# A change to a kernel

A Trainium2 kernel in raw Bass. Each change is traced through the code before it is run; then its result is given, and at the end why.

## The inputs

From the reference program:

~~~python
kernel_name = 'mk_gnn_preln_d4_gnn_r32_a97d9e'
~~~

The reference program's inputs, by name, type and shape:

~~~text
x: float32 [50000, 128]
src: int32 [50000]
dst: int32 [50000]
edge_attr_128: float32 [50000, 128]
edge_attr_32: float32 [50000, 32]
edge_type_8: int32 [50000]
L0_gnn_W1: float32 [256, 128]
L0_gnn_b1: float32 [128]
L0_gnn_W2: float32 [128, 128]
L0_gnn_b2: float32 [128]
L1_gnn_Wk: float32 [128, 128]
L1_gnn_bk: float32 [128]
L1_gnn_Wv: float32 [128, 128]
L1_gnn_bv: float32 [128]
L1_gnn_Wo: float32 [128, 128]
L1_gnn_bo: float32 [128]
L1_gnn_bn1_g: float32 [128]
L1_gnn_bn1_b: float32 [128]
L1_gnn_W1: float32 [256, 128]
L1_gnn_b1: float32 [256]
L1_gnn_W2: float32 [128, 256]
L1_gnn_b2: float32 [128]
L1_gnn_bn2_g: float32 [128]
L1_gnn_bn2_b: float32 [128]
L2_gnn_W_node: float32 [128, 128]
L2_gnn_W_center_node: float32 [128, 128]
L2_gnn_W_concat_node: float32 [256, 128]
L2_gnn_W_edge: float32 [32, 128]
L2_gnn_ln_weight: float32 [128]
L2_gnn_ln_bias: float32 [128]
L3_gnn_weight: float32 [8, 128, 128]
L3_gnn_bias: float32 [128]
~~~

## The kernel

This version passes the check below. Parts that the changes do not touch are left out, as marked.

~~~python
from contextlib import ExitStack
import numpy as np
import concourse.bass as bass
from concourse import mybir
ALU = mybir.AluOpType
ACT = mybir.ActivationFunctionType
F32 = mybir.dt.float32
BF16 = mybir.dt.bfloat16
I32 = mybir.dt.int32
SP = mybir.EngineType.SP
AX = mybir.AxisListType
ACT_ENGINE = mybir.EngineType.Activation
P = 128
D = 128
TILES = 4
# ... lines 16 to 21 left out
SLOPE = (1.0 / 8.0 + 1.0 / 3.0) / 2.0
FAR = float(1 << 22)
LOW = 1e30
HALVES = 2
HALF = ROWS // HALVES
RUN_COLS = D + 2
# ... lines 28 to 61 left out
def live(j, steps):
    return not isinstance(j, int) or 0 <= j < steps
def begun(j):
    return not isinstance(j, int) or j >= 0
def moved(j, u, dmas=1):
    return (j - u % SLOTS) * (16 * dmas // SLOTS) + 16 * dmas
def all_moved(steps, u, dmas=1):
    return len(range(u, steps, SLOTS)) * 16 * dmas
def at(slots, u):
    return slots[u % len(slots)]
# ... lines 72 to 94 left out
def starts_of(nc, k, i, col, n, engine=SP):
# ... lines 96 to 121 left out
    def made(self, name, shape, n=2, dt=F32):
        return self.slots(n, name, shape, dt), self.sem(name + "_ready")
# ... lines 124 to 130 left out
class Norm:
# ... lines 132 to 139 left out
    def moments_of(self, dve, x, i, u):
        for t in range(TILES):
            last = dve.bn_stats(at(self.stats, u)[:, t, :], x[:, t, :])
        last.then_inc(self.stats_done, 1)
        dve.wait_ge(self.stats_done, i + 1)
        if begun(i - 4):
            dve.wait_ge(self.shift_done, i - 3)
        dve.sem_inc(self.turn, 1)
        for t in range(TILES):
            last = dve.bn_aggr(at(self.moments, u)[:, t, :], at(self.stats, u)[:, t, :])
        last.then_inc(self.moments_done, 1)
# ... lines 151 to 170 left out
    def apply(self, act, out, x, func, i, u):
        act.wait_ge(self.shift_done, i + 1)
        for t in range(TILES):
            last = act.activation(out[:, t, :], x[:, t, :], func, bias=at(self.shift, u)[:, t:t + 1],
                                  scale=at(self.rstd, u)[:, t:t + 1])
        return last
class Kept:
    def __init__(self, nc, ctx, size):
        def tile(name, shape, dt=F32):
            return ctx.enter_context(nc.sbuf_tensor(name, shape, dt))
        self.ident = tile("ident", [D, D])
# ... lines 182 to 207 left out
        self.b2_rep = tile("b2_rep", [P, TILES, D])
# ... lines 209 to 242 left out
def prepare(nc, size, a, scratch, out, k):
    S = size.steps
    with Phase(nc, "prep") as ph:
# ... lines 246 to 316 left out
        def _(sp):
# ... lines 318 to 336 left out
            for tile, src in ((k.b2_rep, a["L0_b2"]), (k.ln_w_rep, a["L2_ln_w"]), (k.ln_b_rep, a["L2_ln_b"]),
# ... lines 338 to 368 left out
        def _(pool):
            pool.memset(k.zero[:, :], 0.0).then_inc(zero_ready, 1)
            pool.memset(k.ident[:, :], 0.0).then_inc(consts, 1)
            pool.wait_ge(consts, 1)
            pool.affine_select(out=k.ident[:, :], in_=k.ident[:, :], compare_op=ALU.not_equal, fill=1.0, base=0,
# ... lines 374 to 389 left out
        def _(pe):
            pe.wait_ge(consts, 11)
            pe.wait_ge(lasts_ready, 1)
            pe.transpose(ps_a[0:32, 1, 0:S], totals[:, 0, :], k.ident[0:S, 0:S])
            pe.transpose(ps_a[0:32, 2, 0:S], totals[:, 1, :], k.ident[0:S, 0:S]).then_inc(lasts_turned, 1)
            pe.wait_ge(fronts_ready, 1)
            pe.transpose(ps_b[0:S, 0, 0:32], carried[:, 0, 0:S], k.ident[0:32, 0:32])
            pe.transpose(ps_b[0:S, 1, 0:32], carried[:, 1, 0:S], k.ident[0:32, 0:32]).then_inc(fronts_turned, 1)
            pe.wait_ge(lists_ready, 1)
            for t in range(TILES):
                pe.transpose(ps_a[:, t, 0:S], inv_deg[:, t * P:(t + 1) * P], k.ident[0:S, 0:S])
                pe.transpose(ps_c[:, t, 0:S], first_at[:, t * P:(t + 1) * P], k.ident[0:S, 0:S])
                pe.transpose(ps_e[:, t, 0:S], place_last[:, t * P:(t + 1) * P], k.ident[0:S, 0:S])
                pe.transpose(ps_f[:, t, 0:S], run_slot[:, t * P:(t + 1) * P], k.ident[0:S, 0:S])
                last_one = pe.transpose(ps_g[:, t, 0:S], tail[:, t * P:(t + 1) * P], k.ident[0:S, 0:S])
# ... lines 405 to 412 left out
        def _(dve):
# ... lines 414 to 477 left out
            for h in range(HALVES):
                half = slice(h * HALF, (h + 1) * HALF)
                dve.tensor_scalar(run_slot[:, half], runs[:, half], runs[:, h * HALF:h * HALF + 1], 1.0, ALU.subtract,
                                  ALU.add)
                end = dve.tensor_scalar(tail[:, half], runs[:, half], runs[:, (h + 1) * HALF - 1:(h + 1) * HALF], None,
# ... lines 483 to 493 left out
            done(dve.tensor_tensor(w2_plus_one[:, :], w2[:, :], k.ident[:, :], ALU.add))
# ... lines 495 to 528 left out
def mean_edges(nc, size, a, scratch, k):
    S = size.steps
    with Phase(nc, "e0") as ph:
# ... lines 532 to 535 left out
        x, x_in = ph.loaded("x", [P, TILES, D])
# ... lines 537 to 540 left out
        pick, pick_ready = ph.made("pick", [P, HALVES, 3 * P])
# ... lines 542 to 547 left out
        norm = Norm(ph, "norm")
        ps_t = ph.banks("t")
        ps_c = [ph.ps(f"c{h}", (P, HALVES, RUN_COLS)) for h in range(HALVES)]
        ps_m, ps_r = ph.banks("m"), ph.banks("r")
        block = ph.ctx.enter_context(nc.Block())
        @block.sync
        def _(sp):
# ... lines 555 to 559 left out
            def body(i, u):
                if live(i, S):
                    if begun(i - 4):
                        sp.wait_ge(at(x_in, u), moved(i - 4, u, TILES))
# ... lines 564 to 589 left out
        def _(pool):
            def body(i, u):
                if live(i, S):
# ... lines 593 to 596 left out
                    gather(pool, at(x, u), a["x"], at(idx, u), 0, at(x_in, u))
            each_step(body, S, 0)
        @block.vector
        def _(dve):
            def body(i, u):
# ... lines 602 to 613 left out
                if live(j, S):
# ... lines 615 to 617 left out
                    for t in range(TILES):
                        wide = P * (1 + t % HALVES)
                        ins = dve.tensor_scalar(at(pick, u - 9)[:, t // HALVES, P * (t % HALVES):P * (t % HALVES) + wide],
# ... lines 621 to 631 left out
                if live(j, S):
                    norm.scale_of(dve, j, u - 1, h_ready)
                if live(i, S):
                    dve.wait_ge(at(x_in, u), moved(i, u, TILES))
                    norm.moments_of(dve, at(x, u), i, u)
            each_step(body, S, 9)
        @block.scalar
        def _(act):
            def body(i, u):
                j = i - 1
                if live(j, S):
                    norm.std_of(act, k, j, u - 1)
                j = i - 11
                if live(j, S):
                    act.wait_ge(pack_done, j + 1)
                    if begun(j - 6):
                        act.wait_ge(placed, (j - 5) * HALVES * 16)
                    for b in range(HALVES):
                        ins = act.activation(at(packed, u - 11)[:, HALVES * b:HALVES * b + HALVES, :], ps_c[b][:, :, :],
                                             ACT.Copy)
                    ins.then_inc(packed_ready, 1)
                j = i - 4
                if live(j, S):
                    act.wait_ge(turned, j + 1)
                    if begun(j - 2):
                        act.wait_ge(msg_done, j - 1)
                    act.activation(at(ht, u)[:, :, :], at(ps_t, u)[:, :, :], ACT.Copy).then_inc(ht_ready, 1)
                j = i - 6
                if live(j, S):
                    act.wait_ge(msg_done, j + 1)
                    if begun(j - 2):
                        act.wait_ge(run_ready, j - 1)
                    act.activation(at(msg, u - 6)[:, :], flat(at(ps_m, u - 6)), ACT.Identity, bias=k.b1[:, :]
                                   ).then_inc(msg_ready, 1)
                j = i - 2
                if live(j, S):
                    if begun(j - 2):
                        act.wait_ge(turned, j - 1)
                    norm.apply(act, at(h, u - 2), at(x, u - 2), ACT.Relu, j, u - 2).then_inc(h_ready, 1)
            each_step(body, S, 11)
        @block.tensor
        def _(pe):
            def body(i, u):
                j = i - 5
                if live(j, S):
                    pe.wait_ge(at(edge_in, u - 5), moved(j, u - 5))
                    if begun(j - 2):
                        pe.wait_ge(msg_ready, j - 1)
                    pe.matmul(flat(at(ps_m, u - 5)), k.w1_edge[:, :], at(edge, u - 5)[:, :], start=True, stop=False)
                    pe.wait_ge(ht_ready, j + 1)
                    pe.matmul(flat(at(ps_m, u - 5)), k.w1_node[:, :], flat(at(ht, u - 5)), start=False, stop=True
                              ).then_inc(msg_done, 1)
                j = i - 8
                if live(j, S):
                    pe.wait_ge(run_ready, j + 1)
                    if begun(j - 2):
                        pe.wait_ge(res_ready, j - 1)
                    for t in range(TILES):
                        ins = pe.transpose(at(ps_r, u - 8)[:, t, :], at(run, u - 8)[:, t * P:(t + 1) * P], k.ident[:, :])
                    ins.then_inc(out_done, 1)
                j = i - 3
                if live(j, S):
                    pe.wait_ge(h_ready, j + 1)
                    if begun(j - 2):
                        pe.wait_ge(ht_ready, j - 1)
                    for t in range(TILES):
                        ins = pe.transpose(at(ps_t, u - 3)[:, t, :], at(h, u - 3)[:, t, :], k.ident[:, :])
                    ins.then_inc(turned, 1)
                j = i - 10
                if live(j, S):
                    pe.wait_ge(res_ready, j + 1)
                    pe.wait_ge(pick_ready, j + 1)
                    if begun(j - 1):
                        pe.wait_ge(packed_ready, j)
                    for b in range(HALVES):
                        low, high = HALVES * b, HALVES * b + 1
                        pe.matmul(ps_c[b][:, 0, :], at(pick, u - 10)[:, b, 0:P], at(res, u - 10)[:, low, :], start=True,
                                  stop=False)
                        pe.matmul(ps_c[b][:, 0, :], at(pick, u - 10)[:, b, P:2 * P], at(res, u - 10)[:, high, :],
                                  start=False, stop=True)
                        ins = pe.matmul(ps_c[b][:, 1, :], at(pick, u - 10)[:, b, 2 * P:3 * P],
                                        at(res, u - 10)[:, high, :], start=True, stop=True)
                    ins.then_inc(pack_done, 1)
            each_step(body, S, 10)
def mean_nodes(nc, size, a, scratch, k):
    S = size.steps
    with Phase(nc, "n0") as ph:
        x, x_in = ph.loaded("x", [P, TILES, D])
        mean, mean_in = ph.loaded("mean", [P, TILES, RUN_COLS])
        local_ready = ph.sem("local_ready")
        pick, pick_ready = ph.made("pick", [P, TILES, P])
# ... lines 723 to 729 stand in the diff
        x1_out, h1_out = ph.dma_sems("x1_out"), ph.dma_sems("h1_out")
        kept_ready, mean_done, copy_turn = ph.sem("kept_ready"), ph.sem("mean_done"), ph.sem("copy_turn")
        pool_turn = ph.sem("pool_turn")
        norm = Norm(ph, "norm")
        ps_m = [[ph.ps(f"m{u}{b}", (P, HALVES, D + 1)) for b in range(HALVES)] for u in range(2)]
        ph.sems.append(k.filled)
        block = ph.ctx.enter_context(nc.Block())
        @block.sync
        def _(sp):
            def body(i, u):
                if live(i, S):
                    begins = starts_of(nc, k, i, HALVES, TILES)
                    if begun(i - 4):
                        sp.wait_ge(mean_done, i - 3)
                    for t in range(TILES):
                        sp.dma_start(at(mean, u)[:, t, :], scratch["mean_runs"][bass.ds(begins[t], P), :]
                                     ).then_inc(at(mean_in, u), 16)
                j = i - 1
                if live(j, S):
                    if begun(j - 4):
                        sp.wait_ge(x1_ready, j - 3)
                    sp.dma_start(flat(at(x, u - 1)), rows_of(a["x"], j)).then_inc(at(x_in, u - 1), 16)
            each_step(body, S, 1)
        @block.gpsimd
        def _(pool):
            def body(i, u):
                j = i - 5
                if live(j, S):
                    pool.wait_ge(first_edge_ready, j + 1)
                    pool.wait_ge(h1_ready, j + 1)
                    pool.sem_inc(pool_turn, 1)
                    scatter(pool, scratch["at_first"], at(h1, u - 5), at(first_edge, u - 5), size.rows - 1,
                            at(scattered, u - 5))
            pool.wait_ge(k.filled, 16)
            each_step(body, S, 5)
            for u in range(SLOTS):
                pool.wait_ge(scattered[u], all_moved(S, u, TILES))
        @block.tensor
        def _(pe):
            def body(i, u):
                j = i - 1
# ... lines 771 to 781 stand in the diff
        def _(dve):
            def body(i, u):
                j = i - 2
                if live(j, S):
                    dve.wait_ge(mean_done, j + 1)
                    for b in range(HALVES):
                        half = slice(HALVES * b, HALVES * b + HALVES)
# ... lines 789 to 801 stand in the diff
                        ins = dve.scalar_tensor_tensor(
# ... lines 803 to 813 stand in the diff
                        dve.wait_ge(at(x1_out, u - 2), moved(j - 4, u - 2))
                    if begun(j - 4):
                        dve.wait_ge(h1_ready, j - 3)
                    dve.tensor_tensor(at(x1, u - 2)[:, :, :], at(leaky, u)[:, :, :], at(x, u - 2)[:, :, :], ALU.add
                                      ).then_inc(x1_ready, 1)
                    dve.wait_ge(x1_ready, j + 1)
                    norm.moments_of(dve, at(x1, u - 2), j, u - 2)
                j = i - 4
                if live(j, S):
                    dve.wait_ge(kept_ready, j + 1)
                    if begun(j - 4):
                        dve.wait_ge(at(scattered, u), moved(j - 4, u, TILES))
                    dve.sem_inc(copy_turn, 1)
                    dve.tensor_copy(at(first_edge, u)[:, :],
                                    k.first_edges[:, bass.ds(j, 1), :].rearrange("p a t -> p (a t)")
                                    ).then_inc(first_edge_ready, 1)
                if live(i, S):
                    dve.wait_ge(at(mean_in, u), moved(i, u, TILES))
                    if begun(i - 2):
                        dve.wait_ge(pick_ready, i - 1)
                    local = k.local[:, bass.ds(i, 1), :].rearrange("p a t -> p (a t)")
                    dve.tensor_tensor(local, at(mean, u)[:, :, D + 1],
                                      k.block_at[:, bass.ds(i, 1), :].rearrange("p a t -> p (a t)"), ALU.subtract
                                      ).then_inc(local_ready, 1)
                    dve.wait_ge(local_ready, i + 1)
                    if begun(i - 2):
                        dve.wait_ge(mean_done, i - 1)
                    dve.tensor_tensor(at(pick, u)[:, :, :],
                                      k.place_row[:, 0:P].unsqueeze(1).broadcast_to([P, TILES, P]),
                                      spread(local, P), ALU.is_equal).then_inc(pick_ready, 1)
                j = i - 3
                if live(j, S):
                    norm.scale_of(dve, j, u - 3, h1_ready)
            each_step(body, S, 4)
# ... lines 848 to 853 stand in the diff
                    act.wait_ge(x1_ready, j + 1)
                    act.dma_start(rows_of(scratch["x1"], j), flat(at(x1, u - 3))).then_inc(at(x1_out, u - 3), 16)
                j = i - 4
                if live(j, S):
                    if begun(j - 4):
                        act.wait_ge(at(h1_out, u), moved(j - 4, u))
                    if begun(j - 4):
                        act.wait_ge(at(scattered, u), moved(j - 4, u, TILES))
                    norm.apply(act, at(h1, u), at(x1, u), ACT.Relu, j, u).then_inc(h1_ready, 1)
                j = i - 5
                if live(j, S):
                    act.wait_ge(h1_ready, j + 1)
                    act.dma_start(rows_of(scratch["h1"], j), flat(at(h1, u - 5))).then_inc(at(h1_out, u - 5), 16)
            each_step(body, S, 5)
            for u in range(SLOTS):
                act.wait_ge(x1_out[u], all_moved(S, u))
                act.wait_ge(h1_out[u], all_moved(S, u))
def attention_edges(nc, size, a, scratch, k):
    S = size.steps
    G = S // GROUP
    assert S % GROUP == 0
    GH = GROUP * HEADS
    with Phase(nc, "e1") as ph:
        idx, idx_in = ph.sb("idx", [P, S, 2 * TILES], I32), ph.sem("idx_in")
        half, half_in = ph.sb("half", [P, S, 2 * HALVES]), ph.sem("half_in")
        hs, hs_in = ph.loaded("hs", [P, TILES, D])
        hd, hd_in = ph.loaded("hd", [P, TILES, D])
        keep, keep_in = ph.loaded("keep", [P, ROWS], BF16)
        row, row_in = ph.loaded("row", [P, LISTS * TILES], I32)
        group_keep = ph.slots(2, "group_keep", [GH, ROWS + 1], BF16)
        group_keep_in, group_tail_in = ph.dma_sems("group_keep_in", 2), ph.dma_sems("group_tail_in", 2)
        hst, hst_ready = ph.made("hst", [D, ROWS], HELD)
        hdt, hdt_ready = ph.made("hdt", [D, ROWS], 3)
        kq, kq_ready = ph.made("kq", [D, ROWS])
        pv, pv_ready = ph.made("pv", [P, TILES, D])
        pick, pick_ready = ph.made("pick", [P, TILES, HALF])
        att, att_ready = ph.made("att", [D, ROWS])
        packed, packed_ready = ph.made("packed", [P, TILES, D], 6)
        placed = ph.sem("placed")
        zeroed = ph.sem("zeroed")
        pool_turn = ph.sem("pool_turn")
        hs_turned, hd_turned, k_done, score_done = (ph.sem(n) for n in ("hs_turned", "hd_turned", "k_done", "score_done"))
        v_done, pack_done, out_done, carry_done = (ph.sem(n) for n in ("v_done", "pack_done", "out_done", "carry_done"))
        head_win, consts_ready = ph.sb("head_win", [D, 2 * GH - HEADS]), ph.sem("consts_ready")
        minus_low, one = ph.sb("minus_low", [P, 1]), ph.sb("one", [1, 1])
        score, score_ready = ph.sb("score", [GH, ROWS]), ph.sem("score_ready")
        drop = ph.sb("drop", [GH, ROWS + 1])
        most, spare = ph.sb("most", [GH, ROWS]), ph.sb("spare", [GH, ROWS])
        back, top = ph.sb("back", [GH, ROWS]), ph.sb("top", [GH, ROWS])
        arg, ex, ex_ready = ph.sb("arg", [GH, ROWS]), ph.sb("ex", [GH, ROWS]), ph.sem("ex_ready")
        den, weight = ph.sb("den", [GH, ROWS]), ph.sb("weight", [GH, ROWS])
        through, behind = ph.sb("through", [GH, 1]), ph.sb("behind", [GH, 1])
        start_col = ph.sb("start_col", [GH, 1])
        front, front_drop, front_keep, front_state, back_drop, back_first, back_state, den_front, den_state = (
            ph.sb(n, [1, HEADS, GROUP + 1]) for n in ("front", "front_drop", "front_keep", "front_state", "back_drop",
                                                      "back_first", "back_state", "den_front", "den_state"))
        state_row = ph.sb("state_row", [1, GROUP, HEADS])
        last_top, last_den = ph.sb("last_top", [1, HEADS]), ph.sb("last_den", [1, HEADS])
        fall, fall_ready = ph.sb("fall", [1, HEADS]), ph.sem("fall_ready")
        decay, decay_ready = ph.sb("decay", [1, HEADS]), ph.sem("decay_ready")
        factor, factor_row = ph.sb("factor", [1, HEADS]), ph.sb("factor_row", [1, D])
        factor_col = ph.sb("factor_col", [D, 1])
        carry = ph.slots(3, "carry", [D, 1])
        weight_t, weight_t_ready = ph.made("weight_t", [P, TILES, GH])
        chain = ph.sem("chain")
        (most_done, front_done, back_done, back_state_done, arg_done, den_done, den_state_done, den_back_done,
         den_back_state_done, weight_done, factor_done) = (ph.sem(n) for n in (
             "most_done", "front_done", "back_done", "back_state_done", "arg_done", "den_done", "den_state_done",
             "den_back_done", "den_back_state_done", "weight_done", "factor_done"))
        (most_row, front_col, back_row, back_col, top_ends, den_row, den_col, den_back_row, den_back_col, weight_turned,
         factor_spread) = (ph.sem(n) for n in (
             "most_row", "front_col", "back_row", "back_col", "top_ends", "den_row", "den_col", "den_back_row",
             "den_back_col", "weight_turned", "factor_spread"))
        ps_hs, ps_hd, ps_k, ps_v, ps_p, ps_r = (ph.ps(n) for n in ("hs", "hd", "k", "v", "p", "r"))
        ps_s, ps_x = ph.ps("s", (P, ROWS)), ph.ps("x", (P, ROWS))
        row_at = [slice(n * GH, (n + 1) * GH) for n in range(3)]
        col_at, first_at, end_at, factor_at = GH * 4, GH * 4 + 1, GH * 4 + 1 + HEADS, GH * 4 + 1 + 2 * HEADS
        block = ph.ctx.enter_context(nc.Block())
        def by_head(rows):
            return rows.rearrange("a (t h) -> a h t", h=HEADS)
# ... lines 934 to 940 left out
        def _(sp):
            sp.dma_start(idx[:, :, :], scratch["idx"].rearrange("p (s c) -> p s c", s=S)).then_inc(idx_in, 16)
            sp.dma_start(half[:, :, :].rearrange("p s c -> p (s c)"),
# ... lines 944 to 962 left out
        def _(dve):
# ... lines 964 to 1061 left out
            def carry_step(j):
# ... lines 1063 to 1068 left out
                for h in range(HALVES):
                    own = flat(ps_p)[:, h * HALF:(h + 1) * HALF]
                    new = carry[(j * HALVES + h) % 3]
                    dve.scalar_tensor_tensor(new[:, :], held[0][:, :], half[:, j, HALVES + h:HALVES + h + 1],
                                             own[:, HALF - 1:HALF], ALU.mult, ALU.add)
                    done(dve.scalar_tensor_tensor(own[:, 0:1], held[0][:, :], half[:, j, h:h + 1], own[:, 0:1],
# ... lines 1075 to 1077 left out
            for n in range(STEPS):
# ... lines 1079 to 1122 left out
                if 0 <= j < S:
                    dve.wait_ge(at(row_in, j), moved(j, j))
                    for t in range(TILES):
                        dve.tensor_scalar(at(pick, j)[:, t, 0:HALF - 1], k.place_row[:, 0:HALF - 1],
                                          at(row, j)[:, RUN_SLOT * TILES + t:RUN_SLOT * TILES + t + 1].bitcast(F32), None,
                                          ALU.is_equal)
                    dve.tensor_copy(at(pick, j)[:, :, HALF - 1], values(at(row, j), TAIL)).then_inc(pick_ready, 1)
        @block.scalar
        def _(act):
# ... lines 1132 to 1141 left out
            for n in range(STEPS):
                j = n - 1
                if 0 <= j < S:
# ... lines 1145 to 1147 left out
                    act.activation(at(hst, j)[:, :], flat(ps_hs), ACT.Copy).then_inc(hst_ready, 1)
                g = group_of(n, 0)
                if g is not None:
# ... lines 1151 to 1155 left out
                    act.activation(score[:, :], ps_s[0:GH, :], ACT.Copy)
                    act.activation(drop[:, :], group_keep[g % 2][:, :], ACT.Identity, bias=minus_low[0:GH, :], scale=LOW
                                   ).then_inc(score_ready, 1)
                g = group_of(n, 11)
                if g is not None:
# ... lines 1161 to 1163 left out
                    act.activation(at(weight_t, g)[:, :, :].rearrange("p t c -> p (t c)"), ps_x[:, 0:TILES * GH], ACT.Copy
                                   ).then_inc(weight_t_ready, 1)
                j = n - 34
                if 0 <= j < S:
# ... lines 1168 to 1170 left out
                    act.activation(at(packed, j)[:, :, :], ps_r[:, :, :], ACT.Copy).then_inc(packed_ready, 1)
# ... lines 1172 to 1207 left out
        def _(pe):
            pe.wait_ge(consts_ready, 3)
            def to_row(at_cols, col, ready=None):
                ins = pe.matmul(ps_x[0:1, at_cols], col, k.ident[0:GH, 0:GH], start=True, stop=True)
# ... lines 1212 to 1215 left out
            def ends(tile, ready):
                pe.matmul(ps_x[0:1, first_at:first_at + HEADS], tile[:, 0:1], k.ident[0:GH, 0:HEADS], start=True, stop=True)
                pe.matmul(ps_x[0:1, end_at:end_at + HEADS], tile[:, ROWS - 1:ROWS], k.ident[0:GH, GH - HEADS:GH],
# ... lines 1219 to 1221 left out
            for n in range(STEPS):
# ... lines 1223 to 1231 left out
                if i < S:
# ... lines 1233 to 1235 left out
                    for t in range(TILES):
                        ins = pe.transpose(ps_hs[:, t, :], at(hs, i)[:, t, :], k.ident[:, :])
# ... lines 1238 to 1244 left out
                if i < S:
# ... lines 1246 to 1248 left out
                    for t in range(TILES):
                        ins = pe.transpose(ps_hd[:, t, :], at(hd, i)[:, t, :], k.ident[:, :])
# ... lines 1251 to 1268 left out
                if 0 <= j < S:
# ... lines 1270 to 1273 left out
                    for t in range(TILES):
                        h = t // HALVES
                        ins = pe.matmul(flat(ps_p)[:, h * HALF:(h + 1) * HALF], at(pv, j)[:, t, :], at(pick, j)[:, t, :],
# ... lines 1277 to 1319 left out
                if g is not None:
                    pe.wait_ge(weight_done, g + 1)
                    for t in range(TILES):
                        pe.matmul(ps_x[:, t * GH:(t + 1) * GH], weight[:, t * P:(t + 1) * P], k.ident[0:GH, 0:GH],
# ... lines 1324 to 1335 left out
def attention_nodes(nc, size, scratch, k, held):
    S = size.steps
    with Phase(nc, "n1") as ph:
# ... lines 1339 to 1341 left out
        pick, pick_ready = ph.made("pick", [P, TILES, P], 4)
# ... lines 1343 to 1363 left out
        def _(dve):
            def body(i, u):
                if live(i, S):
                    if begun(i - 4):
                        dve.wait_ge(spread_done, i - 3)
                    dve.tensor_tensor(at(pick, u)[:, :, :],
# ... lines 1370 to 1390 left out
        def _(pe):
            def body(i, u):
                if live(i, S):
# ... lines 1394 to 1396 left out
                    for t in range(TILES):
                        ins = pe.transpose(at(ps_h, u)[:, t, :], at(h1, u)[:, t, :], k.ident[:, :])
# ... lines 1399 to 1404 left out
                    for t in range(TILES):
                        ins = pe.matmul(at(ps_t, u)[:, t, :], at(runs, u)[:, t, :], at(pick, u)[:, t, :], start=True,
# ... lines 1407 to 1434 left out
class BatchNorm:
    def __init__(self, ph, size, stats, gamma_beta, scale, shift):
# ... lines 1437 to 1439 left out
        self.gamma_beta, self.scale, self.shift = gamma_beta, scale, shift
    def vector(self, dve):
        dve.bn_aggr(self.mv[:, :], self.stats).then_inc(self.step, 1)
        dve.wait_ge(self.std_done, 1)
        dve.reciprocal(self.scale[:, :], self.std[:, :]).then_inc(self.step, 1)
        dve.wait_ge(self.step, 2)
        dve.tensor_tensor(self.scale[:, :], self.scale[:, :], self.gamma_beta[:, 0:1], ALU.mult
                          ).then_inc(self.step, 1)
        dve.wait_ge(self.step, 3)
        dve.tensor_tensor(self.shift[:, :], self.mv[:, 0:1], self.scale[:, :], ALU.mult).then_inc(self.step, 1)
# ... lines 1450 to 1456 left out
def feed_forward(nc, size, a, scratch, k, held):
    S = size.steps
    with Phase(nc, "ff") as ph:
# ... lines 1460 to 1483 left out
        ps_m = [ph.banks(f"m{n}") for n in range(2)]
# ... lines 1485 to 1508 left out
        def _(act):
            bn.scalar(act, k)
            def body(i, u):
                if live(i, S):
# ... lines 1513 to 1518 left out
                    act.activation(flat(at(hb, u)), flat(home(tt, held, i)), ACT.Identity, bias=k.bn1_shift[:, :],
                                   scale=k.bn1_scale[:, :]).then_inc(hb_ready, 1)
                j = i - 1
                if live(j, S):
# ... lines 1523 to 1525 left out
                    for n in range(2):
                        ins = act.activation(at(mid, u - 1)[:, n, :], flat(at(ps_m[n], u - 1)), ACT.Relu,
# ... lines 1528 to 1531 left out
        def _(pe):
            def body(i, u):
                if live(i, S):
# ... lines 1535 to 1537 left out
                    for n in range(2):
                        ins = pe.matmul(flat(at(ps_m[n], u)), k.ff1[:, n, :], flat(at(hb, u)), start=True, stop=True)
# ... lines 1540 to 1549 left out
                if i == SUMS_AT:
                    pe.wait_ge(sums_ready, 1)
                    pe.transpose(ps_a[0:32, 0, 0:S], totals[:, 0, :], k.ident[0:S, 0:S]).then_inc(sums_turned, 1)
                if i == SUMS_AT + 2:
                    pe.wait_ge(fronts_ready, 1)
                    pe.transpose(ps_b[0:S, 0, 0:32], carried[:, 0, 0:S], k.ident[0:32, 0:32]).then_inc(fronts_turned, 1)
                if i == BACKS_AT:
                    pe.wait_ge(ends_ready, 1)
                    pe.transpose(ps_a[0:32, 1, 0:S], totals[:, 1, :], k.ident[0:S, 0:S])
                    pe.transpose(ps_a[0:32, 2, 0:S], totals[:, 2, :], k.ident[0:S, 0:S]).then_inc(ends_turned, 1)
                if i == BACKS_AT + 3:
                    pe.wait_ge(backs_ready, 1)
                    pe.transpose(ps_b[0:S, 1, 0:32], carried[:, 1, 0:S], k.ident[0:32, 0:32])
                    pe.transpose(ps_b[0:S, 2, 0:32], carried[:, 2, 1:S + 1], k.ident[0:32, 0:32]).then_inc(backs_turned, 1)
                if i == TURN_AT:
                    pe.wait_ge(inv_ready, 1)
                    for t in range(TILES):
                        ins = pe.transpose(ps_a[:, t, 0:S], inv_rel[:, t * P:(t + 1) * P], k.ident[0:S, 0:S])
# ... lines 1568 to 1673 left out
def second_norm_nodes(nc, size, scratch, k, held):
    S = size.steps
    with Phase(nc, "n3") as ph:
        ut, ut_in = ph.loaded("ut", [D, ROWS])
        x1, x1_in = ph.loaded("x1", [P, TILES, D])
# ... lines 1679 to 1688 left out
        norm = Norm(ph, "norm")
# ... lines 1690 to 1693 left out
        def _(sp):
            def body(i, u):
                if live(i, S):
# ... lines 1697 to 1701 left out
                    sp.dma_start(flat(at(x1, u)), rows_of(scratch["x1"], i)).then_inc(at(x1_in, u), 16)
# ... lines 1703 to 1724 left out
        def _(act):
            bn.scalar(act, k)
            def body(i, u):
                if live(i, S):
# ... lines 1729 to 1731 left out
                    act.activation(at(vt, u)[:, :], at(ut, u)[:, :], ACT.Identity, bias=k.bn2_shift[:, :],
                                   scale=k.bn2_scale[:, :]).then_inc(vt_ready, 1)
                j = i - 3
                if live(j, S):
# ... lines 1736 to 1738 left out
                    act.activation(at(h2t, u - 3)[:, :, :], at(ps_h, u - 3)[:, :, :], ACT.Copy).then_inc(h2t_ready, 1)
                j = i - 2
                if live(j, S):
# ... lines 1742 to 1748 left out
                    norm.apply(act, at(h2, u - 2), home(x2, held, j), ACT.Relu, j, u - 2).then_inc(h2_ready, 1)
                j = i - 1
                if live(j, S):
                    norm.std_of(act, k, j, u - 1)
# ... lines 1753 to 1757 left out
        def _(pe):
            def body(i, u):
                if live(i, S):
# ... lines 1761 to 1763 left out
                    for t in range(TILES):
                        ins = pe.transpose(at(ps_v, u)[:, t, :], at(vt, u)[:, t * P:(t + 1) * P], k.ident[:, :])
# ... lines 1766 to 1776 left out
                if live(j, S):
# ... lines 1778 to 1780 left out
                    for t in range(TILES):
                        ins = pe.transpose(at(ps_h, u)[:, t, :], at(h2, u - 2)[:, t, :], k.ident[:, :])
# ... lines 1783 to 1785 left out
        def _(dve):
            bn.vector(dve)
            def body(i, u):
                if live(i - 2, S):
                    norm.scale_of(dve, i - 2, u - 2, h2_ready)
                j = i - 1
                if live(j, S):
# ... lines 1793 to 1798 left out
                    dve.tensor_tensor(home(x2, held, j)[:, :, :], at(ps_v, u - 1)[:, :, :], at(x1, u - 1)[:, :, :],
# ... lines 1800 to 1806 left out
                    norm.moments_of(dve, home(x2, held, j), j, u - 1)
# ... lines 1808 to 1814 left out
def gated_edges(nc, size, a, scratch, k):
    S = size.steps
    with Phase(nc, "e2") as ph:
# ... lines 1818 to 1885 left out
        def _(dve):
            def body(i, u):
                j = i - 1
                if live(j, S):
# ... lines 1890 to 1899 left out
                    for t in range(TILES):
                        half = slice(t // 2 * HALF, (t // 2 + 1) * HALF)
                        ins = dve.tensor_tensor_reduce(spare[t][:, :], at(same, u - 1)[:, t, :], k.place_row[:, half],
# ... lines 1903 to 1924 left out
                if live(i, S):
# ... lines 1926 to 1931 left out
                    for t in range(TILES):
                        half = slice(t // 2 * HALF, (t // 2 + 1) * HALF)
                        ins = dve.tensor_scalar(at(same, u)[:, t, :], at(keys, u)[:, half], at(mine, u)[:, t:t + 1],
# ... lines 1935 to 1949 left out
        def _(act):
            def body(i, u):
                if live(i, S):
# ... lines 1953 to 1955 left out
                    act.activation(at(gate, u)[:, :, :], ps_g[:, :, :], ACT.Copy).then_inc(gate_ready, 1)
                j = i - 3
                if live(j, S):
# ... lines 1959 to 1962 left out
                    act.activation(at(res, u - 3)[:, :, :], at(ps_r, u - 3)[:, :, :], ACT.Copy).then_inc(res_ready, 1)
                j = i - 2
                if live(j, S):
# ... lines 1966 to 1968 left out
                    act.activation(at(sums, u)[:, :, :], at(ps_s, u)[:, :, :], ACT.Copy).then_inc(sums_ready, 1)
            run_steps(act, body, S, 3)
        @block.tensor
        def _(pe):
            def body(i, u):
# ... lines 1974 to 1981 left out
                if live(i, S):
# ... lines 1983 to 1985 left out
                    for t in range(TILES):
                        ins = pe.transpose(ps_t[:, t, :], at(hd, u)[:, t, :], k.ident[:, :])
# ... lines 1988 to 2005 left out
                if live(j, S):
# ... lines 2007 to 2010 left out
                    for t in range(TILES):
                        half = slice(t // 2 * HALF, (t // 2 + 1) * HALF)
                        ins = pe.matmul(flat(at(ps_s, u))[:, half], at(msg, u)[:, t, :], at(same, u - 2)[:, t, :],
# ... lines 2014 to 2016 left out
def gated_nodes(nc, size, scratch, k, held):
    S = size.steps
    with Phase(nc, "n4") as ph:
# ... lines 2020 to 2027 left out
        norm = Norm(ph, "norm")
# ... lines 2029 to 2047 left out
        def _(pe):
            def body(i, u):
                if live(i, S):
# ... lines 2051 to 2053 left out
                    pe.matmul(flat(at(ps_z, u)), k.ident[:, :], flat(at(low, u)), start=True, stop=False)
                    pe.wait_ge(at(high_in, u), moved(i, u))
                    pe.matmul(flat(at(ps_z, u)), k.ident[:, :], flat(at(high, u)), start=False, stop=True
# ... lines 2057 to 2059 left out
        def _(dve):
            def body(i, u):
# ... lines 2062 to 2068 left out
                if live(i, S):
                    dve.wait_ge(z_done, i + 1)
                    norm.moments_of(dve, at(ps_z, u), i, u)
# ... lines 2072 to 2080 left out
                if live(j, S):
                    norm.scale_of(dve, j, u - 1, zn_ready)
            each_step(body, S, 3)
        @block.scalar
        def _(act):
            def body(i, u):
                j = i - 1
                if live(j, S):
                    norm.std_of(act, k, j, u - 1)
                j = i - 2
                if live(j, S):
                    if begun(j - 3):
                        act.wait_ge(zw_ready, j - 2)
                    norm.apply(act, at(zn, j), at(ps_z, u - 2), ACT.Identity, j, u - 2).then_inc(zn_ready, 1)
# ... lines 2095 to 2101 left out
def relation_edges(nc, size, a, scratch, k):
    S = size.steps
    with Phase(nc, "e3") as ph:
# ... lines 2105 to 2119 left out
        norm = Norm(ph, "norm")
        ps_t, ps_y, ps_k = ph.ps("t"), ph.ps("y"), ph.ps("k")
        ps_m, ps_r = ph.banks("m"), ph.banks("r")
# ... lines 2123 to 2157 left out
        def _(dve):
            def body(i, u):
# ... lines 2160 to 2181 left out
                if live(j, S):
                    norm.scale_of(dve, j, u - 1, part_ready,
                                  k.inv_rel[:, bass.ds(j, 1), :].rearrange("p a t -> p (a t)"))
                if live(i, S):
# ... lines 2186 to 2191 left out
                    norm.moments_of(dve, at(xb, u), i, u)
            run_steps(dve, body, S, 8, 12)
        @block.scalar
        def _(act):
            def body(i, u):
                j = i - 1
                if live(j, S):
                    norm.std_of(act, k, j, u - 1)
                j = i - 4
                if live(j, S):
# ... lines 2202 to 2204 left out
                    act.activation(at(part_t, u)[:, :], flat(ps_t), ACT.Copy).then_inc(part_t_ready, 1)
                j = i - 7
                if live(j, S):
# ... lines 2208 to 2210 left out
                    act.activation(at(msg, u - 7)[:, :], flat(at(ps_m, u - 7)), ACT.Copy).then_inc(msg_ready, 1)
                j = i - 10
                if live(j, S):
# ... lines 2214 to 2216 left out
                    act.activation(at(res, u - 10)[:, :, :], at(ps_r, u - 10)[:, :, :], ACT.Copy).then_inc(res_ready, 1)
                j = i - 2
                if live(j, S):
                    if begun(j - 2):
                        act.wait_ge(turned, j - 1)
                    norm.apply(act, at(part, u - 2), at(xb, u - 2), ACT.Relu, j, u - 2).then_inc(part_ready, 1)
            run_steps(act, body, S, 10, 16)
        @block.tensor
        def _(pe):
            def body(i, u):
                j = i - 9
                if live(j, S):
# ... lines 2229 to 2231 left out
                    for t in range(TILES):
                        ins = pe.transpose(at(ps_r, u - 9)[:, t, :], at(run, u - 9)[:, t * P:(t + 1) * P],
                                           k.ident[:, :])
                    ins.then_inc(out_done, 1)
                j = i - 3
                if live(j, S):
# ... lines 2238 to 2240 left out
                    for t in range(TILES):
                        ins = pe.transpose(ps_t[:, t, :], at(part, u - 3)[:, t, :], k.ident[:, :])
                    ins.then_inc(turned, 1)
                j = i - 6
                if live(j, S):
# ... lines 2246 to 2248 left out
                    for r in range(RELS):
                        ins = pe.matmul(flat(at(ps_m, u - 6)), k.rel_w[:, r, :], at(by_rel, u - 6)[:, r, :],
# ... lines 2251 to 2268 left out
    S = size.steps
# ... lines 2270 to 2320 left out
def kernel(**inputs):
# ... lines 2322 to 2326 left out
    S, R = size.steps, size.rows
# ... lines 2328 to 2331 left out
    before = np.concatenate([np.full(1, -1, i32), dst[:-1]])
# ... lines 2333 to 2365 left out
    scratch = {n: table(n, (R, D)) for n in ("x1", "h1", "at_first", "x2", "x3")}
# ... lines 2367 to 2383 left out
~~~

## The check

Each version is built for the chip and then run in the instruction-level simulator with its race detector on. The run must end, and the outputs must be finite and agree with the reference within bounds. A version can fail by a data race, a semaphore race, a deadlock, NaN or inf, wrong values, a read of memory that it has not written, or a refusal by the build. The simulator fills memory that was never written with NaN and refuses most reads of bytes that still belong to an earlier tile.

## Change 1, to the kernel above

~~~diff
--- before.py
+++ after.py
@@ -723,7 +723,7 @@
         absent, absent_ready = ph.made("absent", [P, TILES])
         first_edge, first_edge_ready = ph.made("first_edge", [P, TILES], 4, I32)
         scattered = ph.dma_sems("scattered")
-        biased, biased_ready = ph.made("biased", [P, TILES, D])
+        scaled, scaled_ready = ph.made("scaled", [P, TILES, D])
         leaky, leaky_ready = ph.made("leaky", [P, TILES, D])
         x1, x1_ready = ph.made("x1", [P, TILES, D], 4)
         h1, h1_ready = ph.made("h1", [P, TILES, D], 4)
@@ -771,11 +771,13 @@
                 if live(j, S):
                     pe.wait_ge(pick_ready, j + 1)
                     if begun(j - 2):
-                        pe.wait_ge(biased_ready, j - 1)
+                        pe.wait_ge(leaky_ready, j - 1)
                         pe.wait_ge(kept_ready, j - 1)
                     for t in range(TILES):
-                        ins = pe.matmul(at(ps_m, u - 1)[t // HALVES][:, t % HALVES, :], at(pick, u - 1)[:, t, :],
-                                        at(mean, u - 1)[:, t, 0:D + 1], start=True, stop=True)
+                        pe.matmul(at(ps_m, u - 1)[t // HALVES][:, t % HALVES, :], at(pick, u - 1)[:, t, :],
+                                  at(mean, u - 1)[:, t, 0:D + 1], start=True, stop=False)
+                        ins = pe.matmul(at(ps_m, u - 1)[t // HALVES][:, t % HALVES, 0:D], k.ident[:, :],
+                                        k.b2_rep[:, t, :], start=False, stop=True)
                     ins.then_inc(mean_done, 1)
             each_step(body, S, 1)
         @block.vector
@@ -789,13 +791,6 @@
                         ins = dve.tensor_scalar(at(absent, u)[:, half], at(ps_m, u)[b][:, :, D], 0.5, FAR, ALU.is_lt,
                                                 ALU.mult)
                     ins.then_inc(absent_ready, 1)
-                    if begun(j - 2):
-                        dve.wait_ge(leaky_ready, j - 1)
-                    for b in range(HALVES):
-                        half = slice(HALVES * b, HALVES * b + HALVES)
-                        ins = dve.tensor_tensor(at(biased, u)[:, half, :], at(ps_m, u)[b][:, :, 0:D],
-                                                k.b2_rep[:, half, :], ALU.add)
-                    ins.then_inc(biased_ready, 1)
                     dve.wait_ge(absent_ready, j + 1)
                     for b in range(HALVES):
                         half = slice(HALVES * b, HALVES * b + HALVES)
@@ -803,11 +798,14 @@
                             k.first_edges[:, bass.ds(j, 1), half].rearrange("p a t -> p (a t)"), at(ps_m, u)[b][:, :, D],
                             -1.0, at(absent, u)[:, half], ALU.add, ALU.add)
                     ins.then_inc(kept_ready, 1)
-                    dve.wait_ge(biased_ready, j + 1)
+                    dve.wait_ge(scaled_ready, j + 1)
                     if begun(j - 2):
                         dve.wait_ge(x1_ready, j - 1)
-                    dve.scalar_tensor_tensor(at(leaky, u)[:, :, :], at(biased, u)[:, :, :], SLOPE,
-                                             at(biased, u)[:, :, :], ALU.mult, ALU.max).then_inc(leaky_ready, 1)
+                    for b in range(HALVES):
+                        half = slice(HALVES * b, HALVES * b + HALVES)
+                        ins = dve.tensor_tensor(at(leaky, u)[:, half, :], at(ps_m, u)[b][:, :, 0:D],
+                                                at(scaled, u)[:, half, :], ALU.max)
+                    ins.then_inc(leaky_ready, 1)
                     dve.wait_ge(leaky_ready, j + 1)
                     dve.wait_ge(at(x_in, u - 2), moved(j, u - 2))
                     if begun(j - 4):
@@ -848,6 +846,15 @@
         @block.scalar
         def _(act):
             def body(i, u):
+                j = i - 2
+                if live(j, S):
+                    act.wait_ge(mean_done, j + 1)
+                    if begun(j - 2):
+                        act.wait_ge(leaky_ready, j - 1)
+                    for b in range(HALVES):
+                        half = slice(HALVES * b, HALVES * b + HALVES)
+                        ins = act.activation(at(scaled, u)[:, half, :], at(ps_m, u)[b][:, :, 0:D], ACT.Copy, scale=SLOPE)
+                    ins.then_inc(scaled_ready, 1)
                 j = i - 3
                 if live(j, S):
                     norm.std_of(act, k, j, u - 3)
~~~

### Trace

1. Hunks in order.
- Hunk 1: `biased`/`biased_ready` become `scaled`/`scaled_ready`, same shape [P, TILES, D] fp32, two slots, one semaphore.
- Hunk 2 (PE): the wait on `biased_ready` becomes `leaky_ready`. Each t now issues two matmuls into `ps_m`, the second being `k.ident` by `k.b2_rep[:, t, :]` into columns 0:D with `start=False, stop=True`.
- Hunk 3 (DVE): the bias add goes, along with its wait on `leaky_ready` and its increment.
- Hunk 4 (DVE): the wait is on `scaled_ready`, and `leaky` is now the max of `ps_m` and `scaled`, in two halves.
- Hunk 5 (ACT): a new first block for j = i - 2 reads `ps_m`, writes `scaled` and increments `scaled_ready`.

2. Space. One SBUF pair replaces another of equal size, and the semaphore count is equal. `ps_m` keeps four tiles of 2 * 129 * 4 = 1032 bytes, each inside a 2 KiB bank. Nothing grows.

3. Does the second matmul add, or does it overwrite? Bank m00 for u = 0, b = 0 receives this sequence:
- t = 0, first matmul, `start=True`: clears the bank's bits and writes columns 0..128.
- t = 0, second matmul: columns 0..127, bits set, so it adds.
- t = 1, first matmul, `start=True`: clears the whole bank's bits, not its data, and writes columns 129..257.
- t = 1, second matmul: adds to 129..256.

No later matmul touches t = 0's columns, so losing their bits costs nothing. The Trainium skill's PSUM page gives exactly this rule: bits are cleared over the bank and data stays. PE matmuls complete in program order, so the pairs do not swap. Bank m01 takes t = 2 and 3 in the same way.

4. Column D is written with `stop=False` and is not covered by the second matmul. Is it readable? Its value is finished by the first matmul. The skill says `last_mm` has no observable effect, and that a synchronised read inside a group is allowed. `mean_done` rides on the t = 3 second matmul, after every write. Whether the simulator objects to an unclosed column is not stated; a small residue of risk stays.

5. Value of the second product: `k.ident` transposed times `b2_rep[:, t, :]` is [128,128] by [128,128], giving `b2_rep[:, t, :]`. The output slice is [128,128], so the shapes agree. Both operands are fp32 (`tile(..., dt=F32)`), as are `pick` and `mean`. The old add used the same `k.b2_rep[:, half, :]`. `k.ident` is built in `prepare` and used by PE in earlier phases; `b2_rep` is loaded there and was already read in this phase. Column D gets no bias, so `absent` and `kept` are unaltered.

6. ACT operand: `ACT.Copy` with `scale=SLOPE`, PSUM fp32 in, SBUF fp32 out. ACTIVATE computes func(scale * in + bias), so `scaled` = SLOPE * b. SLOPE = (0.125 + 0.3333) / 2 = 0.2292, which lies between 0 and 1, so max(b, SLOPE * b) equals the old form. The DVE op has one PSUM input and one SBUF input, which is inside the one-PSUM-input rule. Widths are [P, 2, 128] on all three operands.

7. PE overwrite of `ps_m`. For j = 2 (i = 3, slot 0) PE waits `leaky_ready` >= 1 and `kept_ready` >= 1. The readers of slot 0 at step 0 are:
- `absent`, completed before `kept` by `dve.wait_ge(absent_ready, j + 1)`;
- `kept` itself, counted by `kept_ready`;
- ACT's `scaled`, counted by `scaled_ready`, on which DVE waits before `leaky`;
- `leaky`, counted.

All are covered, the ACT read transitively. For j = 5 the waits are >= 4, which is step 3 of slot 1. For the last, j = S - 1, the waits name step S - 3. The increments sit on the second half's instruction of a strict FIFO engine whose next overlapping use is guarded by that count.

8. `scaled` slots. ACT at j = 2 writes slot 0 after `leaky_ready` >= 1, so step 0's read is finished. Both engines index `at(scaled, u)` with j = i - 2, and u and u - 2 have the same parity. `leaky` itself is rewritten only after `x1_ready` >= j - 1, whose instruction was its reader. The removed wait on `leaky_ready` guarded only `biased`, which no longer exists.

9. First trips. i = 2: DVE waits `mean_done` >= 1 (PE body 1), runs `absent` and `kept`, then waits `scaled_ready` >= 1. ACT body 2 opens with the scaled block on the same `mean_done` >= 1. It proceeds.

10. Can the new ACT to DVE wait close a cycle? In body i DVE needs ACT's first block of body i, hence ACT body i - 1 entire. That holds `std_of` for step i - 4, whose moments come from DVE body i - 2. It holds `apply` for step i - 5, whose shift comes from `scale_of` in DVE body i - 2. It also holds DMA waits and pool waits on older steps. ACT's block also waits `leaky_ready` for step i - 4, from DVE body i - 2. `scale_of` at the end of DVE body i - 1 needs ACT's std in body i - 1, which sits behind nothing from DVE body i. PE body i waits `leaky_ready` of step i - 3, from DVE body i - 1, while DVE body i needs step i - 2's mean from PE body i - 1. Every edge goes backward.

11. Drain trips: `each_step(body, S, 5)` on ACT reaches i = S + 4, and j = i - 2 is live up to i = S + 1. DVE runs to S + 3. Each step gets one `scaled_ready` increment and one wait, with no surplus.

12. Do ACT and DVE touch one bank at once? ACT reads `at(ps_m, u)[b][:, :, 0:D]` right after `mean_done` >= j + 1. DVE after the same wait reads column D for `absent` and then `kept`. Nothing orders these. The skill says ScalarE and VectorE reads on one bank and quadrant raise PSUM_COLLISION on silicon, and can return wrong data. So the change adds a genuine hardware hazard. Both are reads, however, and no byte is altered, so a detector that looks for a write among the pair stays silent. Whether this one counts two reads of a bank as a conflict is not shown by the printed lines. Before the change DVE was the only reader of `ps_m`, so the passing code does not settle it. This suspicion stays open.

13. Semaphore sharing: `mean_done` has PE as its only incrementer; SP, DVE and now ACT only wait on it. `scaled_ready` comes only from ACT and `leaky_ready` only from DVE. No wait is met by mixed increments.

14. Weighing. Values, slots, counts and progress all close. The riskiest new access is ACT's read of `ps_m`. Against PE's overwrite it is closed by `dve.wait_ge(scaled_ready, j + 1)` ahead of the `leaky_ready` increment that PE awaits. Against DVE's column D reads it is unordered, and would show as A's rival, a bank conflict, only if read against read is checked. The forecast is a pass, with that conflict as the main alternative.

Verdict before the run: it passes the check (chance of passing: 66 in 100).

### Result

The version failed with a data race.

~~~text
PsumBankConflict: PSUM bank conflict (core 0): Activation READ(n0_m00) and the earlier DVE READ(n0_m00) both use PSUM bank 0, partitions 0-31, and nothing orders them: the earlier instruction is DVE instruction #1777 and engine Activation is only synchronized with DVE instructions through #1774.
Prior Instruction I-17527 : DVE TensorScalarPtr wait:S[n0_mean_done]>=1 out=[dt.float32@n0_absent0_set:[[4, 128], [1, 2]]] in=[dt.float32@n0_m00_set+128:[[258, 128], [129, 2]], 0.5, 4194304] op0=AluOpType.is_lt reverse0=False op1=AluOpType.mult reverse1=False apply_transpose=False is_tensor_scalar_addr=False is_scalar_tensor_tensor=False is_tensor_tensor_scan=False negate_second_output=False 
Current Instruction I-21611 : ACT Activation wait:S[n0_mean_done]>=1 out=[dt.float32@n0_scaled0_set:[[512, 128], [1, 256]]] in=[dt.float32@n0_m00_set:[[258, 128], [129, 2], [1, 128]], 0, 0.22916666666666666, 0] func=ActivationFunctionType.Copy 
~~~

## Trying a fix

Step 12 found this. The Activation read of `n0_m00` is the b = 0 `scaled` instruction, and DVE #1777 is `absent` reading column D; both wait only for `mean_done` >= 1. ACT must follow `absent` and `kept`, which `kept_ready` >= j + 1 counts for both banks.

~~~diff
--- before.py
+++ after.py
@@ -850,4 +850,5 @@
                 if live(j, S):
                     act.wait_ge(mean_done, j + 1)
+                    act.wait_ge(kept_ready, j + 1)
                     if begun(j - 2):
                         act.wait_ge(leaky_ready, j - 1)
~~~

Each bank is now read by `absent` and `kept`, then by ACT, then by `leaky` behind `scaled_ready`; PE follows behind `leaky_ready`. The new wait closes no cycle, since `kept` precedes the DVE wait for ACT in its body and needs only PE and DVE. No space or count changes. The remaining risk is a hidden fault, chiefly in column D, written with `stop=False`, whose first read already ran without complaint. Chance of passing: 88 in 100.

The patched version passed the check.

The run confirms that ordering ACT behind `kept` cures the fault, and that the reads of column D pass; the patched version was not run on a chip. "needs only PE and DVE" is false of `kept`: DVE reaches it after the previous body's `scaled_ready` wait on ACT, an edge that still goes backward. ACT gives up overlap with `absent` and `kept` in the other bank. Moving DVE's `scaled_ready` wait above `absent`, in place of the new wait, would also order the pair by the printed lines; it was not run.

## Why change 1 failed

The rule comes from the message and from the Trainium skill's PSUM page: two engines on one bank and quadrant at once conflict, reads against reads included, even at disjoint columns. Before the change DVE alone read `ps_m` after `mean_done`, so its own order was enough. A chip would be harmed whenever the reads overlap: the page gives error 1004 and mostly wrong data for colliding reads.

The trace in hindsight. Step 12 found the exact pair and the missing order, then set it aside: "a detector that looks for a write among the pair stays silent". That detector was assumed. The PSUM page that step 12 cites counts reads against reads, and the two identical waits on `mean_done` were printed. The order is missing at every j, so step 12 should have closed as a failure.

Step 14 then ranked this open fault below a pass, against the evidence it had. Step 7's coverage argument is sound for PE's overwrite but does not order ACT against DVE. Steps 3, 7, 8, 10 and 11 hold. Step 4's worry about `stop=False` is settled for the simulator by the patched version, which passes and leaves those matmuls alone.

To carry over. When a change gives a second engine an access to a PSUM tile, look for a semaphore, or a chain of them, that orders it against each access by the first engine to that bank and quadrant, reads and disjoint columns included. Waits by two engines on the same producer count do not by themselves order the two with each other.
